# A change to a kernel

A Trainium2 kernel in raw Bass. Each change is traced through the code before it is run; then its result is given, and at the end why.

## The inputs

From the reference program:

~~~python
kernel_name = 'mk_xattn_ffn_d1_seqx_r8_50bb1d'
~~~

The reference program's inputs, by name, type and shape:

~~~text
x: float32 [64, 64, 256]
ctx_2048: float32 [64, 64, 256]
L0_xattn_q_w: float32 [256, 256]
L0_xattn_q_b: float32 [256]
L0_xattn_k_w: float32 [256, 256]
L0_xattn_k_b: float32 [256]
L0_xattn_v_w: float32 [256, 256]
L0_xattn_v_b: float32 [256]
L0_xattn_k_img_w: float32 [256, 256]
L0_xattn_k_img_b: float32 [256]
L0_xattn_v_img_w: float32 [256, 256]
L0_xattn_v_img_b: float32 [256]
L0_xattn_o_w: float32 [256, 256]
L0_xattn_o_b: float32 [256]
L0_xattn_norm_q_w: float32 [256]
L0_xattn_norm_k_w: float32 [256]
L0_xattn_norm_k_img_w: float32 [256]
L0_ffn_gate_w: float32 [8, 256]
L0_ffn_w1: float32 [8, 352, 256]
L0_ffn_w2: float32 [8, 256, 176]
~~~

## The kernel

This version passes the check below. Parts that the changes do not touch are left out, as marked.

~~~python
from contextlib import ExitStack
import numpy as np
import concourse.bass as bass
from concourse import mybir
ALU = mybir.AluOpType
ACT = mybir.ActivationFunctionType
AX = mybir.AxisListType
F32 = mybir.dt.float32
F32R = mybir.dt.float32r
F16 = mybir.dt.float16
BF16 = mybir.dt.bfloat16
I32 = mybir.dt.int32
U32 = mybir.dt.uint32
P = 128
B, L, D = 64, 64, 256
NH, HD = 16, 16
NE, FI = 8, 176
KC = D // P
NB = P // L
T = B * L
NT = T // P
NPAIR = NH // 2
NQ = NPAIR // KC
KX = D + HD
VW = HD + 1
IMG_LEN = 257
DG = D + NE
assert L <= IMG_LEN
REG = T + P
ROWS = NE * REG + P
ROW = D + 2
NSLOT = 72
RING = 12
YRING = 4
assert NSLOT * P >= 2 * T + NE * (P - 1) - P + 1 and NSLOT % RING == 0 and RING % YRING == 0
EW = 2 * KC * FI + 2 * D
FA, FB = P, FI - P
WS = NE * EW // NT
assert WS * NT == NE * EW
SKEW = 4
LAST = NT + 7
class Tile:
    def __init__(self, j, s):
        self.n = j * SKEW + s
        self.slot = s % SKEW
        self.par = s % 2
        self.quad = j + s // SKEW
        self.pair = j * 2 + s // 2
        self.live = not isinstance(j, int) or 0 <= self.n < NT
        self.twins = j * 2 + s // 2
def need(eng, sem, value):
    if isinstance(value, int) and value <= 0:
        return
    eng.wait_ge(sem, value)
def need_alone(eng, passed, sem, value):
    need(eng, sem, value)
    if not isinstance(value, int):
        eng.sem_inc(passed, 1)
def build(nc, x, ctx_t, w_proj, w_out, w_exp, w_gate, bias, norm_q, norm_k, out):
    sorted_rows = nc.dram_tensor("sorted_rows", (ROWS, ROW), F32, kind="Internal").ap()
    expert_out = nc.dram_tensor("expert_out", (2 * T, D), F32, kind="Internal").ap()
    with ExitStack() as stack:
        build_in(nc, stack, x, ctx_t, w_proj, w_out, w_exp, w_gate, bias, norm_q, norm_k, out,
                 sorted_rows, expert_out)
def build_in(nc, stack, x, ctx_t, w_proj, w_out, w_exp, w_gate, bias, norm_q, norm_k, out,
             sorted_rows, expert_out):
    def sb(name, shape, dt):
        return stack.enter_context(nc.sbuf_tensor(name, shape, dt))
    def sem(name):
        return stack.enter_context(nc.semaphore(name))
    bank = stack.enter_context(nc.psum_tensor("bank", [P, 8, 512], F32))
# ... lines 72 to 74 left out
    ones_b = sb("ones_b", [P, P], BF16)
    head_of = sb("head_of", [P, NPAIR, P], BF16)
    expert_no = sb("expert_no", [P, NE], F32)
    slot_no = sb("slot_no", [1, NSLOT], F32)
# ... lines 79 to 110 left out
    ms_eps = sb("ms_eps", [P, 2, 2], F32)
    r_qk = sb("r_qk", [P, 2, 2], F32)
    v_sb = sb("v_sb", [P, 2, 2, NPAIR, VW], F32)
    v_bd = sb("v_bd", [P, 2, NB, 2, NPAIR * VW], F32)
    qp = sb("qp", [P, 2, NQ, 2, KC, NB, L], F16)
    q_hl = sb("q_hl", [P, 2, D], F16)
    late = sb("late", [P, 4096], F32)
    qn = late[:, 0:D]
    kn = late[:, D:D + 2 * 2 * KX].rearrange("p (b x) -> p b x", b=2)
    kp = late[:, D + 4 * KX:D + 4 * KX + 4 * 2 * P].bitcast(F16).rearrange(
        "p (u n b c q l) -> p u n b c q l", u=2, n=2, b=NB, c=KC, q=2)
    neg_max = sb("neg_max", [P, 2, P], BF16)
    neg_max_t = sb("neg_max_t", [P, 2, P], BF16)
    probs = sb("probs", [P, 2, NB * NPAIR * L], F32)
    wp_f = probs[:, :, :].rearrange("p a b -> p (a b)")
    r_sum = sb("r_sum", [P, 2, NH], F32)
# ... lines 127 to 158 left out
    def words(t, pattern):
        return t.rearrange(pattern)
# ... lines 161 to 179 left out
    def flat(t):
        return t.rearrange("p q l -> p (q l)")
    def k_parts(t, part):
        return kp[:, t.par, part].rearrange("p b c q l -> p (c q) b l")
# ... lines 184 to 195 left out
    dve_setup = sem("dve_setup")
# ... lines 197 to 201 left out
    names = """ln1_stats ln1_mean ln1_veps ln1_rstd ln1_shift xn_ready x_transposed xt_h_ready xt_l_ready
        ct_h_ready ct_ready k_projected projected v_ready q_squared k_squared qk_veps qk_rstd qn_ready kn_ready
        k_transposed k_h_ready k_l_ready q_transposed q_h_ready q_l_ready max_scored max_found neg_hi_ready neg_max_ready
        neg_max_transposed neg_max_t_ready scored probs_ready weighed sum_inverted att_ready
        att_transposed at_h_ready at_l_ready o_projected x1_ready ln2_stats ln2_mean ln2_veps
        ln2_rstd row_ready row2_ready x_gate_ready logit_ready we_h_ready we_ready ids_set""".split()
    S = {n: sem(n) for n in names}
    pair_names = "tops no_ready gap_ready choice_ready e_gap_ready routed place_ready filled_new place_sel place_sum place_set weight_set1 weight_set2 weight_set3".split()
    R = {n: sem(n) for n in pair_names}
# ... lines 211 to 215 left out
    F = {n: sem(n) for n in names2}
# ... lines 217 to 220 left out
    qp_bank = bank[:, 1, :]
    kv_bank = bank[:, 2, :]
    kq_bank = bank[:, 3, :]
    score_bank = bank[:, 4:6, :].rearrange("p a b -> p (a b)")
# ... lines 225 to 228 left out
    SETUP_POOL = 21
    SETUP_POOL_FIRST = 6
    SETUP_DVE = 15
    SETUP_DVE_QK = 13
    SETUP_DVE_ONES = 8
    WQK = 2 * KC * D
    def send_pads(eng, first):
        eng.wait_ge(plan, 1)
        for e in range(first, NE, 2):
            at = eng.value_load(pad_at[0:1, e:e + 1], min_val=0, max_val=NE * REG)
            eng.dma_start(sorted_rows[bass.ds(at, P), :], pad_rows[:, :]).then_inc(pads_sent, 16)
    @block.sync
    def _(sp):
# ... lines 242 to 255 left out
        def load_ctx(t):
            need_alone(sp, sp_passed, S["ct_ready"], t.n - 1)
            sp.dma_start(ctx_in[:, t.par, :], ctx_t[bass.ds(t.n * P, P), :]).then_inc(ctx_loaded[t.par], 16)
        def load_weights(t):
            need_alone(sp, sp_passed, S["we_ready"], t.n - 1)
            sp.dma_start(we_f[:, t.par, :], w_exp[bass.ds(t.n * P, P), :]).then_inc(we_loaded[t.par], 16)
        def spread_q(t):
            need_alone(sp, sp_passed, S["q_l_ready"], t.n + 1)
            need_alone(sp, sp_passed, S["scored"], t.n - 1)
            if t.n == 0:
                sp.wait_ge(q_cleared, 1)
            for g in range(NQ):
                part = slice(g * 2 * HD, (g + 1) * 2 * HD)
                sp.dma_start(qp[part, t.par, g, :, :, :, :].rearrange("p n c b l -> p (n c b l)"),
                             q_hl[part, :, :].rearrange("p n x -> p (n x)")).then_inc(q_spread[t.par], 16)
        def spread_v(t):
            need_alone(sp, sp_passed, S["v_ready"], t.n + 1)
            need_alone(sp, sp_passed, S["weighed"], t.n - 1)
            for b in range(NB):
                for q in range(2):
                    sp.dma_start(v_bd[q * L:(q + 1) * L, t.par, b, q, :],
                                 v_sb[b * L:(b + 1) * L, t.par, q, :, :].rearrange("p g d -> p (g d)")
                                 ).then_inc(v_spread[t.par], 16)
# ... lines 279 to 298 left out
        def row_of(slot):
            return sp.value_load(slot_row[0:1, bass.ds(slot, 1)], min_val=0, max_val=NE * REG)
        def load_slot(r, at):
            sp.dma_start(hs[:, r, :], sorted_rows[bass.ds(at, P), :]).then_inc(hs_loaded[r], 16)
# ... lines 303 to 320 left out
    def _(pool):
        done = [0]
        def setup(ins):
            done[0] += 1
            ins.then_inc(pool_setup, 1)
        def after():
            pool.wait_ge(pool_setup, done[0])
        def ctx_lo(t):
            need_alone(pool, pool_passed, S["ct_h_ready"], t.n + 1)
            need_alone(pool, pool_passed, S["k_projected"], t.n - 1)
            src = ctx_in[:, t.par, :].rearrange("p (c n) -> p c n", c=KC)
            pool.tensor_tensor(ct_l[:, t.par, :, :], src, ct_h[:, t.par, :, :].bitcast(F32),
                               ALU.subtract).then_inc(S["ct_ready"], 1)
        def weights_lo(t):
            need_alone(pool, pool_passed, S["we_h_ready"], t.n + 1)
            cols = bass.ds(t.n * WS, WS)
            pool.tensor_tensor(we_l[:, cols], we_f[:, t.par, :], we_h[:, cols].bitcast(F32),
                               ALU.subtract).then_inc(S["we_ready"], 1)
        def inv_sqrt(t, out_, tmp, in_, scale, eps, ready, mid, done_):
            need_alone(pool, pool_passed, ready, t.n + 1)
            pool.tensor_scalar(tmp, in_, scale, eps, ALU.mult, ALU.add).then_inc(mid, 1)
            need_alone(pool, pool_passed, mid, t.n + 1)
            pool.tensor_tensor(out_, tmp, half_neg[:, 0:tmp.shape[1]], ALU.pow).then_inc(done_, 1)
        def ln1(t):
            need_alone(pool, pool_passed, S["xn_ready"], t.n - 1)
            inv_sqrt(t, rstd[:, t.slot, :], veps[:, t.slot, :], mean_var[:, t.par, 1:2], 1.0, 1e-5,
                     S["ln1_mean"], S["ln1_veps"], S["ln1_rstd"])
            need_alone(pool, pool_passed, S["ln1_rstd"], t.n + 1)
            pool.tensor_scalar(shift[:, t.par, :], mean_var[:, t.par, 0:1], rstd[:, t.slot, :], -1.0, ALU.mult, ALU.mult
                               ).then_inc(S["ln1_shift"], 1)
        def qk_rms(t):
            need_alone(pool, pool_passed, S["qn_ready"], t.n - 1)
            need_alone(pool, pool_passed, S["kn_ready"], t.n - 1)
            need_alone(pool, pool_passed, S["q_squared"], t.n + 1)
            inv_sqrt(t, r_qk[:, t.par, :], ms_eps[:, t.par, :], sumsq[:, t.par, :], 1.0 / D, 1e-6,
                     S["k_squared"], S["qk_veps"], S["qk_rstd"])
        def ln2(t):
            need_alone(pool, pool_passed, S["row_ready"], t.n - 1)
            inv_sqrt(t, rstd2[:, t.slot, :], veps2[:, t.par, :], mean_var2[:, t.par, 1:2], 1.0, 1e-5,
                     S["ln2_mean"], S["ln2_veps"], S["ln2_rstd"])
        def weights(a, b, pp):
            need_alone(pool, pool_passed, R["e_gap_ready"], (a.pair + 1) * 2)
            need_alone(pool, pool_passed, S["row2_ready"], b.n + 1)
            w = row[:, :, a.slot:a.slot + 2, D + 1:D + 2].rearrange("p k m d -> p k (m d)")
            pool.tensor_scalar(one_e[:, :], e_gap[:, pp, :], 1.0, 1.0, ALU.mult, ALU.add).then_inc(R["weight_set1"], 1)
            need_alone(pool, pool_passed, R["weight_set1"], a.pair + 1)
            pool.tensor_tensor(w[:, 0, :], one_e[:, :], one_neg[:, :], ALU.pow).then_inc(R["weight_set2"], 1)
            need_alone(pool, pool_passed, R["weight_set2"], a.pair + 1)
            pool.tensor_tensor(w[:, 1, :], e_gap[:, pp, :], w[:, 0, :], ALU.mult).then_inc(R["weight_set3"], 1)
        def set_ids(t):
            need_alone(pool, pool_passed, S["row2_ready"], t.n + 1)
            pool.tensor_copy(row[:, :, t.slot, D:D + 1].bitcast(I32), result_row[:, :, bass.ds(t.n, 1)]
                             ).then_inc(S["ids_set"], 1)
        def send(t, k):
            need_alone(pool, pool_passed, S["ids_set"], t.n + 1)
            need_alone(pool, pool_passed, R["place_set"], t.pair + 1)
            need_alone(pool, pool_passed, R["weight_set3"], t.pair + 1)
            pool.indirect_dma_start(
                sorted_rows, bass.IndirectOffsetOnAxis(ap=place_i[:, t.slot // 2, k, t.par:t.par + 1], axis=0),
                row[:, k, t.slot, :], None, bounds_check=ROWS - 1, oob_is_err=False
            ).then_inc(row_sent[k][t.slot], 16)
        def turn(j, s):
            if Tile(j, s + 1).live:
                ctx_lo(Tile(j, s + 1))
            if Tile(j, s - 7).live:
                send(Tile(j, s - 7), 1)
            if Tile(j, s).live:
                qk_rms(Tile(j, s))
            if s % 2 == 0 and Tile(j, s - 6).live:
                weights(Tile(j, s - 6), Tile(j, s - 5), (s - 6) // 2 % 2)
            if Tile(j, s - 6).live:
                set_ids(Tile(j, s - 6))
                send(Tile(j, s - 6), 0)
            if Tile(j, s - 3).live:
                ln2(Tile(j, s - 3))
            if Tile(j, s + 2).live:
                ln1(Tile(j, s + 2))
            if Tile(j, s).live:
                weights_lo(Tile(j, s))
        setup(pool.memset(ident[:, :], 0.0))
        setup(pool.memset(half_neg[:, :], -0.5))
        setup(pool.memset(one_neg[:, :], -1.0))
        setup(pool.iota(zero_one[:, 1:2], [[0, 1]], base=0, channel_multiplier=1,
                        allow_small_or_imprecise_dtypes=True))
        pool.wait_ge(pool_setup, 1)
        setup(pool.affine_select(out=ident[:, :], in_=ident[:, :], compare_op=ALU.not_equal, fill=1.0,
                                 base=0, pattern=[[-1, P]], channel_multiplier=1))
        setup(pool.memset(ones_b[:, :], 1.0))
        assert done[0] == SETUP_POOL_FIRST, done[0]
        setup(pool.memset(below[:, :], 0.0))
        setup(pool.memset(head_of[:, :, :], 0.0))
        setup(pool.memset(upto[:, :, :], 1.0))
        after()
        setup(pool.affine_select(out=below[:, :], in_=below[:, :], compare_op=ALU.is_ge, fill=1.0,
                                 base=0, pattern=[[-1, P]], channel_multiplier=1))
        setup(pool.affine_select(out=upto[:, :, :], in_=upto[:, :, :], compare_op=ALU.is_ge, fill=0.0,
                                 base=0, pattern=[[1, NE], [-1, NE]], channel_multiplier=0))
        ln1(Tile(0, 0))
        ln1(Tile(0, 1))
        ctx_lo(Tile(0, 0))
        for base in (0, -NH):
            after()
            v = head_of[0:2 * NH, :, :].rearrange("r g (q m) -> r g q m", q=2)
            setup(pool.affine_select(out=v, in_=v, compare_op=ALU.not_equal, fill=1.0, base=base,
                                     pattern=[[-2, NPAIR], [-1, 2], [0, L]], channel_multiplier=1))
        setup(pool.tensor_copy(ident_b[:, :], ident[:, :]))
        setup(pool.iota(expert_no[:, :], [[1, NE]], base=0, channel_multiplier=0,
                        allow_small_or_imprecise_dtypes=True))
        setup(pool.iota(slot_no[:, :], [[1, NSLOT]], base=0, channel_multiplier=0,
                        allow_small_or_imprecise_dtypes=True))
        setup(pool.iota(filled[:, :], [[REG, NE]], base=0, channel_multiplier=0,
                        allow_small_or_imprecise_dtypes=True))
        setup(pool.iota(region_no[:, :], [[REG, NE]], base=0, channel_multiplier=0,
                        allow_small_or_imprecise_dtypes=True))
        setup(pool.iota(result_row[:, :, :], [[1, 2], [2, NT]], base=0, channel_multiplier=2 * NT))
        setup(pool.memset(pad_rows[:, :], 0.0))
        after()
        setup(pool.iota(pad_rows[:, D:D + 1].bitcast(I32), [[0, 1]], base=2 * T, channel_multiplier=1))
        assert done[0] == SETUP_POOL, done[0]
        pool.memset(qp[:, :, :, :, :, :, :].rearrange("p u g n c b l -> p (u g n c b l)").bitcast(F32), 0.0
                    ).then_inc(q_cleared, 1)
        turns_sp(pool, turn)
        def send_y(j, r):
            need_alone(pool, pool_passed, F["y_ready"], j * RING + r + 1)
            pool.indirect_dma_start(
                expert_out, bass.IndirectOffsetOnAxis(ap=hs[:, r, D:D + 1].bitcast(U32), axis=0),
                y_sb[:, r % YRING, :], None, bounds_check=2 * T - 1, oob_is_err=False
            ).then_inc(y_sent[r % YRING], 16)
        for j in range(NSLOT // RING):
# ... lines 450 to 452 left out
    def _(act):
        def xt_hi(t):
            act.wait_ge(S["x_transposed"], t.n + 1)
            need(act, S["projected"], t.n - 1)
            act.copy(xt_h[:, t.par, :, :], tr_bank[:, 0:D].rearrange("p (c n) -> p c n", c=KC)
                     ).then_inc(S["xt_h_ready"], 1)
        def ln1_norm(t):
            act.wait_ge(S["ln1_shift"], t.n + 1)
            need(act, S["x_transposed"], t.n - 1)
            act.activation(xn[:, t.par, :], x1[:, t.at, :], ACT.Identity, bias=shift[:, t.par, :],
                           scale=rstd[:, t.slot, :]).then_inc(S["xn_ready"], 1)
        def k_hi(t):
            act.wait_ge(S["k_transposed"], t.n + 1)
            need(act, S["scored"], t.n - 1)
            act.copy(k_parts(t, 0), kq_bank.rearrange("p (x b l) -> p x b l", b=NB, l=L)
                     ).then_inc(S["k_h_ready"], 1)
        def q_hi(t):
            act.wait_ge(S["q_transposed"], t.n + 1)
            if t.n >= 1:
                act.wait_ge(q_spread[1 - t.par], (t.n + 1) // 2 * 16 * NQ)
            act.copy(q_hl[:, 0, :], kq_bank[:, 0:D]).then_inc(S["q_h_ready"], 1)
        def ctx_hi(t):
            act.wait_ge(ctx_loaded[t.par], (t.twins + 1) * 16)
            need(act, S["k_projected"], t.n - 1)
            act.copy(ct_h[:, t.par, :, :], ctx_in[:, t.par, :].rearrange("p (c n) -> p c n", c=KC)
                     ).then_inc(S["ct_h_ready"], 1)
        def weights_hi(t):
            act.wait_ge(we_loaded[t.par], (t.twins + 1) * 16)
            act.copy(we_h[:, bass.ds(t.n * WS, WS)], we_f[:, t.par, :]).then_inc(S["we_h_ready"], 1)
        def row_copy(t):
            act.wait_ge(S["row_ready"], t.n + 1)
            if t.quads_ok:
                act.wait_ge(row_sent[1][t.slot], t.quad * 16)
            act.copy(row[:, 1, t.slot, 0:D], row[:, 0, t.slot, 0:D]).then_inc(S["row2_ready"], 1)
        def neg_max_rows(t):
            act.wait_ge(S["neg_max_transposed"], t.n + 1)
            need(act, S["scored"], t.n - 1)
            act.copy(neg_max_t[:, t.par, :], mo_bank[:, 0:P // 2].bitcast(BF16)
                     ).then_inc(S["neg_max_t_ready"], 1)
        def k_square(t):
            act.wait_ge(S["k_projected"], t.n + 1)
            need(act, S["k_squared"], t.n)
            need(act, S["qk_veps"], t.n - 1)
            act.activation(square[:, 1, :], kv_bank[:, 0:D], ACT.Square,
                           accum_out=sumsq[:, t.par, 1:2]).then_inc(S["k_squared"], 1)
        def q_square(t):
            act.wait_ge(S["projected"], t.n + 1)
            need(act, S["q_squared"], t.n)
            act.activation(square[:, 0, :], qp_bank[:, 0:D], ACT.Square,
                           accum_out=sumsq[:, t.par, 0:1]).then_inc(S["q_squared"], 1)
        def v_copy(t):
            act.wait_ge(S["k_projected"], t.n + 1)
            if t.twins_ok:
                act.wait_ge(v_spread[t.par], t.twins * 64)
            else:
                act.wait_ge(dve_setup, SETUP_DVE)
            act.copy(v_sb[:, t.par, :, :, 0:HD],
                     kv_bank[:, D:2 * D].rearrange("p (q g d) -> p q g d", q=2, g=NPAIR)
                     ).then_inc(S["v_ready"], 1)
        def att_hi(t):
            act.wait_ge(S["att_transposed"], t.n + 1)
            need(act, S["o_projected"], t.n - 1)
            act.copy(at_h[:, t.par, :, :], av_bank[:, 0:D].rearrange("p (c n) -> p c n", c=KC)
                     ).then_inc(S["at_h_ready"], 1)
        def softmax_exp(t):
            act.wait_ge(S["scored"], t.n + 1)
            need(act, S["weighed"], t.n - 1)
            act.activation(probs[:, t.par, :], score_bank, ACT.Exp).then_inc(S["probs_ready"], 1)
        def k_scale(t):
            act.wait_ge(S["qk_rstd"], t.n + 1)
            need(act, S["k_transposed"], t.n - 1)
            dst = kn[:, t.par, :].rearrange("p (q x) -> p q x", q=2)[:, :, 0:D].rearrange(
                "p q (g r d) -> p q g r d", g=NPAIR, r=2)[:, :, :, 0, :]
            act.activation(dst, kv_bank[:, 0:D].rearrange("p (g q d) -> p q g d", g=NPAIR, q=2), ACT.Copy,
                           scale=r_qk[:, t.par, 1:2]).then_inc(S["kn_ready"], 1)
        def gap_exp(a, b, pp):
            act.wait_ge(R["gap_ready"], a.pair + 1)
            act.wait_ge(S["ln2_rstd"], b.n + 1)
            for m, t in enumerate((a, b)):
                act.activation(e_gap[:, pp, m:m + 1], gap[:, pp, m:m + 1], ACT.Exp, scale=rstd2[:, t.slot, :]
                               ).then_inc(R["e_gap_ready"], 1)
        def turn(j, s):
            def tile(lag):
                t = Tile(j, s - lag)
                static = isinstance(j, int)
                t.twins_ok = not static or t.n >= 2
                t.quads_ok = not static or t.n >= 4
                t.at = t.n if static else bass.ds(t.n, 1)
                return t
            if tile(1).live:
                k_hi(tile(1))
            if tile(0).live:
                xt_hi(tile(0))
            if tile(-1).live:
                ln1_norm(tile(-1))
            if tile(-1).live:
                ctx_hi(tile(-1))
            if tile(1).live:
                q_hi(tile(1))
            if tile(2).live:
                neg_max_rows(tile(2))
            if tile(0).live:
                k_square(tile(0))
            if tile(0).live:
                q_square(tile(0))
            if tile(3).live:
                att_hi(tile(3))
            if tile(0).live:
                v_copy(tile(0))
            if tile(0).live:
                weights_hi(tile(0))
                k_scale(tile(0))
            if tile(2).live:
                softmax_exp(tile(2))
            if tile(4).live:
                row_copy(tile(4))
            if s % 2 == 1 and tile(5).live:
                gap_exp(tile(5), tile(4), (s - 5) // 2 % 2)
        def split_hi(n):
            act.wait_ge(w_loaded[n], 16)
            act.copy(wp_h[:, 2 * n:2 * n + 2, :, 0:D], wp_f[:, n * WQK:(n + 1) * WQK].rearrange(
                "p (m c n) -> p m c n", m=2, c=KC)).then_inc(w_hi_ready, 1)
        t = Tile(0, 0)
        t.at = 0
        split_hi(0)
        ctx_hi(t)
        act.wait_ge(bias_loaded, 16)
        act.wait_ge(bias_cleared, 1)
        act.copy(bias_hl[0:2, :, 0:D], bias_f).then_inc(bias_parts_ready, 1)
        act.wait_ge(pool_setup, SETUP_POOL_FIRST)
        act.activation(bias_f, bias_f, ACT.Copy, scale=zero_one[:, 1:2]).then_inc(bias_parts_ready, 1)
        ln1_norm(t)
        split_hi(1)
        turns_sp(act, turn)
        send_pads(act, 1)
        def hst_hi(m, p):
            act.wait_ge(F["h2_transposed"], m + 1)
            need(act, F["gate_up"], m - 1)
            act.copy(hst_h[:, p, :, :], bank[:, p, 0:D].rearrange("p (c n) -> p c n", c=KC)
                     ).then_inc(F["h2_h_ready"], 1)
        def silu(m, p):
            act.wait_ge(F["gate_up"], m + 1)
            need(act, F["act_ready"], m - 1)
            act.activation(silu_g[:, p, :], bank[:, 2 + p, 0:FI], ACT.Silu).then_inc(F["silu_ready"], 1)
        def au_hi(m, p):
            act.wait_ge(F["act_transposed"], m + 1)
            need(act, F["y_done"], m - 1)
            act.copy(au_h[:, p, :, :], bank[:, 4 + p, 0:2 * P].rearrange("p (n m) -> p n m", n=2)
                     ).then_inc(F["au_h_ready"], 1)
        def y_copy(m, r, reuse, q):
            act.wait_ge(F["y_done"], m + 1)
            if reuse is not None:
                act.wait_ge(y_sent[r], reuse)
            act.copy(y_sb[:, r, :], bank[:, 6 + q, 0:D]).then_inc(F["y_ready"], 1)
        def turn2(j, r, static):
            i = j * RING + r
            if not static or i < NSLOT:
                hst_hi(i, r % 2)
            if not static or 0 <= i - 1 < NSLOT:
                silu(i - 1, (r - 1) % 2)
            if not static or 0 <= i - 2 < NSLOT:
                au_hi(i - 2, r % 2)
            if not static or 0 <= i - 3 < NSLOT:
                m = i - 3
                turnsback = (j * (RING // YRING) + (r - 3) // YRING) * 16
                y_copy(m, (r - 3) % YRING, turnsback if not static or m >= YRING else None, (r - 3) % 2)
        slots(act, turn2)
        ov = out.rearrange("(t p) d -> p t d", p=P)
# ... lines 621 to 624 left out
    def _(dve):
        done = [0]
        def setup(ins):
            done[0] += 1
            ins.then_inc(dve_setup, 1)
        def after():
            dve.wait_ge(dve_setup, done[0])
# ... lines 632 to 644 left out
        def centre_gate():
            dve.wait_ge(gate_w_loaded, 16)
            dve.wait_ge(mean_ready, 1)
            dve.tensor_tensor(gate_c[:, :, :], gate_w, mo_bank[:, mean_cols].unsqueeze(1).to_broadcast([P, KC, NE]),
                              ALU.subtract).then_inc(gate_centred, 1)
            dve.wait_ge(gate_centred, 1)
            for c in range(KC):
                dve.tensor_scalar(gate_b[:, c, :], gate_c[:, c, :], o_bias[:, c:c + 1], float(D), ALU.mult, ALU.mult
                                  ).then_inc(gate_centred, 1)
            split_gate(0, gate_c[:, :, :])
        def split_gate(m, w):
            setup(dve.tensor_copy(wp_h[:, m, :, gate_cols], w))
            after()
            setup(dve.tensor_tensor(wp_l[:, m, :, gate_cols], w, wp_h[:, m, :, gate_cols].bitcast(F32), ALU.subtract))
        def fold_gate():
            dve.wait_ge(fold_ready, 1)
            o_gate, o_hl = mo_bank[0:2, o_cols], bias_hl[0:2, 3, gate_cols]
            dve.tensor_scalar(gate_o[:, :], o_gate, zero_one[:, 1:2], None, ALU.mult).then_inc(gate_done, 1)
            dve.tensor_copy(o_hl, o_gate).then_inc(gate_done, 1)
            fold = mo_bank[:, fold_cols].rearrange("p (c e) -> p c e", c=KC)
            dve.tensor_copy(wp_h[:, 3, :, gate_cols], fold).then_inc(gate_done, 1)
            dve.wait_ge(gate_done, 3)
            dve.scalar_tensor_tensor(o_hl, o_hl.bitcast(F32), zero_one[:, 0:1], gate_o[:, :], ALU.mult, ALU.add
                                     ).then_inc(gate_done, 1)
            dve.tensor_tensor(wp_l[:, 3, :, gate_cols], fold, wp_h[:, 3, :, gate_cols].bitcast(F32), ALU.subtract
                              ).then_inc(gate_done, 1)
        def split_lo(n):
            dve.wait_ge(w_hi_ready, n + 1)
            setup(dve.tensor_tensor(wp_l[:, 2 * n:2 * n + 2, :, 0:D],
                                    wp_f[:, n * WQK:(n + 1) * WQK].rearrange("p (m c n) -> p m c n", m=2, c=KC),
                                    wp_h[:, 2 * n:2 * n + 2, :, 0:D].bitcast(F32), ALU.subtract))
        def split_biases():
            dve.wait_ge(pool_setup, SETUP_POOL_FIRST)
            setup(dve.tensor_scalar(zero_one[:, 0:1], zero_one[:, 1:2], -2.0, 1.0, ALU.mult, ALU.add))
            after()
            dve.wait_ge(bias_parts_ready, 2)
            setup(dve.scalar_tensor_tensor(bias_h4, bias_h4.bitcast(F32), zero_one[:, 0:1], bias_f, ALU.mult, ALU.add))
        def join_norms():
            dve.wait_ge(norms_loaded, 32)
            setup(dve.scalar_tensor_tensor(qk_norm[:, :], qk_norm[:, :], HD ** -0.5, k_norm, ALU.mult, ALU.mult))
        def ln1_stats(t, loaded):
            if loaded is not None:
                dve.wait_ge(loaded, 32 if loaded is x_rest else 16)
            dve.bn_stats(stats[:, t.par, :], x1[:, t.at, :]).then_inc(S["ln1_stats"], 1)
        def ln1_mean(t):
            need(dve, S["xn_ready"], t.n - 1)
            need_alone(dve, dve_passed, S["ln1_stats"], t.n + 1)
            dve.bn_aggr(mean_var[:, t.par, :], stats[:, t.par, :]).then_inc(S["ln1_mean"], 1)
        def xt_lo(t):
            dve.wait_ge(S["xt_h_ready"], t.n + 1)
            need(dve, S["projected"], t.n - 1)
            dve.tensor_tensor(xt_l[:, t.par, :, :], tr_bank[:, 0:D].rearrange("p (c n) -> p c n", c=KC),
                              xt_h[:, t.par, :, :].bitcast(F32), ALU.subtract).then_inc(S["xt_l_ready"], 1)
        def k_lo(t):
            dve.wait_ge(S["k_h_ready"], t.n + 1)
            need(dve, S["scored"], t.n - 1)
            dve.tensor_tensor(k_parts(t, 1), kq_bank.rearrange("p (x b l) -> p x b l", b=NB, l=L), k_parts(t, 0), ALU.subtract).then_inc(S["k_l_ready"], 1)
        def q_lo(t):
            dve.wait_ge(S["q_h_ready"], t.n + 1)
            dve.tensor_tensor(q_hl[:, 1, :], kq_bank[:, 0:D], q_hl[:, 0, :], ALU.subtract
                              ).then_inc(S["q_l_ready"], 1)
        def find_max(t):
            dve.wait_ge(S["max_scored"], t.n + 1)
            dve.tensor_reduce(row_max, score_bank.rearrange("p (h k) -> p h k", h=NH),
                              AX.X, ALU.max).then_inc(S["max_found"], 1)
        def neg_max_hi(t):
            dve.wait_ge(S["max_found"], t.n + 1)
            need(dve, S["neg_max_transposed"], t.n - 1)
            dve.tensor_scalar(neg_max[:, t.par, 0:NH], row_max, -1.0, None, ALU.mult
                              ).then_inc(S["neg_hi_ready"], 1)
        def neg_max_lo(t):
            dve.wait_ge(S["neg_hi_ready"], t.n + 1)
            dve.scalar_tensor_tensor(neg_max[:, t.par, NH:2 * NH], row_max, -1.0,
                                     neg_max[:, t.par, 0:NH], ALU.mult, ALU.subtract
                                     ).then_inc(S["neg_max_ready"], 1)
        def invert_sums(t):
            dve.wait_ge(S["weighed"], t.n + 1)
            v = av_bank[:, 0:NH * VW].rearrange("p (h d) -> p h d", h=NH)
            dve.reciprocal(r_sum[:, t.par, :], v[:, :, HD:VW].rearrange("p h d -> p (h d)")).then_inc(S["sum_inverted"], 1)
        def normalise(t):
            v = av_bank[:, 0:NH * VW].rearrange("p (h d) -> p h d", h=NH)
            dve.wait_ge(S["sum_inverted"], t.n + 1)
            need(dve, S["att_transposed"], t.n - 1)
            dve.tensor_tensor(att[:, t.par, :, :], v[:, :, 0:HD],
                              r_sum[:, t.par, :].unsqueeze(2).to_broadcast([P, NH, HD]), ALU.mult
                              ).then_inc(S["att_ready"], 1)
        def att_lo(t):
            dve.wait_ge(S["at_h_ready"], t.n + 1)
            need(dve, S["o_projected"], t.n - 1)
            dve.tensor_tensor(at_l[:, t.par, :, :], av_bank[:, 0:D].rearrange("p (c n) -> p c n", c=KC),
                              at_h[:, t.par, :, :].bitcast(F32), ALU.subtract).then_inc(S["at_l_ready"], 1)
        def q_scale(t):
            dve.wait_ge(S["qk_rstd"], t.n + 1)
            need(dve, S["q_transposed"], t.n)
            dve.scalar_tensor_tensor(qn, qp_bank[:, 0:D], r_qk[:, t.par, 0:1], qk_norm[:, :], ALU.mult, ALU.mult).then_inc(S["qn_ready"], 1)
        def gate_of_x(t):
            dve.wait_ge(S["q_squared"], t.n + 1)
            dve.tensor_scalar(x_gate[:, t.slot, :], qp_bank[:, gate_cols], veps[:, t.slot, :], rstd[:, t.slot, :],
                              ALU.mult, ALU.mult).then_inc(S["x_gate_ready"], 1)
        def residual(t):
            dve.wait_ge(S["o_projected"], t.n + 1)
            dve.tensor_tensor(x1[:, t.at, :], mo_bank[:, 0:D], x1[:, t.at, :], ALU.add).then_inc(S["x1_ready"], 1)
            dve.tensor_tensor(logit[:, t.par, :], mo_bank[:, gate_cols], x_gate[:, t.slot, :], ALU.add
                              ).then_inc(S["logit_ready"], 1)
            need_alone(dve, dve_passed, S["x1_ready"], t.n + 1)
            dve.bn_stats(stats2[:, t.par, :], x1[:, t.at, :]).then_inc(S["ln2_stats"], 1)
            need(dve, S["row_ready"], t.n - 1)
            need_alone(dve, dve_passed, S["ln2_stats"], t.n + 1)
            dve.bn_aggr(mean_var2[:, t.par, :], stats2[:, t.par, :]).then_inc(S["ln2_mean"], 1)
        def ln2_norm(t):
            dve.wait_ge(S["ln2_rstd"], t.n + 1)
            if t.quads_ok:
                dve.wait_ge(row_sent[0][t.slot], t.quad * 16)
            dve.tensor_scalar(row[:, 0, t.slot, 0:D], x1[:, t.at, :], mean_var2[:, t.par, 0:1], rstd2[:, t.slot, :],
                              ALU.subtract, ALU.mult).then_inc(S["row_ready"], 1)
        def choose(a, b, pp):
            if a.first:
                dve.wait_ge(pool_setup, SETUP_POOL)
            need_alone(dve, dve_passed, S["logit_ready"], b.n + 1)
            for m in range(2):
                dve.max(top8[:, m, :], logit[:, m, :]).then_inc(R["tops"], 1)
            need_alone(dve, dve_passed, R["tops"], (a.pair + 1) * 2)
            for m in range(2):
                dve.max_index(top8_no[:, m, :], top8[:, m, :], logit[:, m, :]).then_inc(R["no_ready"], 1)
            dve.tensor_tensor(gap[:, pp, :], top8[:, :, 1], top8[:, :, 0], ALU.subtract).then_inc(R["gap_ready"], 1)
            dve.wait_ge(R["no_ready"], a.pair * 3 + 2)
            dve.tensor_copy(top_no[:, :, :], top8_no[:, :, 0:2]).then_inc(R["no_ready"], 1)
            dve.wait_ge(R["no_ready"], a.pair * 3 + 3)
            for k in range(2):
                dve.tensor_tensor(chosen[:, pp, k, :, :], expert_no[:, :].unsqueeze(1).to_broadcast([P, 2, NE]),
                                  top_no[:, :, k:k + 1].to_broadcast([P, 2, NE]), ALU.is_equal
                                  ).then_inc(R["choice_ready"], 1)
            dve.wait_ge(R["choice_ready"], a.pair * 3 + 2)
            dve.tensor_tensor(chosen_b[:, pp, :, :], chosen[:, pp, 0, :, :], chosen[:, pp, 1, :, :], ALU.add
                              ).then_inc(R["choice_ready"], 1)
        def route(a, b, pp):
            dve.wait_ge(R["routed"], a.pair + 1)
            counts = tr_bank[:, count_cols]
            dve.tensor_tensor(place[:, :, :], counts[:, 0:2 * NE].rearrange("p (m e) -> p m e", m=2),
                              filled[:, :].unsqueeze(1).to_broadcast([P, 2, NE]), ALU.add
                              ).then_inc(R["place_ready"], 1)
            dve.wait_ge(R["place_ready"], a.pair + 1)
            dve.tensor_tensor(filled[:, :], filled[:, :], counts[:, 2 * NE:3 * NE], ALU.add
                              ).then_inc(R["filled_new"], 1)
            dve.tensor_tensor(place_of[:, :, :, :], chosen[:, pp, :, :, :],
                              place[:, :, :].unsqueeze(1).to_broadcast([P, 2, 2, NE]), ALU.mult
                              ).then_inc(R["place_sel"], 1)
            dve.wait_ge(R["place_sel"], a.pair + 1)
            dve.tensor_reduce(place_f[:, :, :], place_of[:, :, :, :], AX.X, ALU.add).then_inc(R["place_sum"], 1)
            dve.wait_ge(R["place_sum"], a.pair + 1)
            if a.sent is not None:
                for sent in row_sent:
                    dve.wait_ge(sent[a.slot], a.sent)
                    dve.wait_ge(sent[b.slot], a.sent)
            dve.tensor_copy(place_i[:, pp, :, :], place_f[:, :, :]).then_inc(R["place_set"], 1)
        def turn(j, s):
            def tile(lag):
                t = Tile(j, s - lag)
                static = isinstance(j, int)
                t.twins_ok = not static or t.n >= 2
                t.quads_ok = not static or t.n >= 4
                t.at = t.n if static else bass.ds(t.n, 1)
                t.sent = t.quad * 16 if t.quads_ok else None
                return t
            ahead = tile(-2) if tile(-2).live else None
            if tile(1).live:
                k_lo(tile(1))
            if tile(0).live:
                xt_lo(tile(0))
            if isinstance(j, int) and j == s == 0:
                rest_of_setup()
            if tile(2).live:
                find_max(tile(2))
                neg_max_hi(tile(2))
            if tile(3).live:
                invert_sums(tile(3))
            if tile(2).live:
                neg_max_lo(tile(2))
            if tile(1).live:
                q_lo(tile(1))
            if tile(3).live:
                normalise(tile(3))
            if ahead:
                n = j * SKEW + s + 2 if isinstance(j, int) else None
                ln1_stats(ahead, {2: x_second, 8: x_third, 9: x_rest}.get(n))
                ln1_mean(ahead)
            if tile(4).live:
                ln2_norm(tile(4))
            if tile(3).live:
                att_lo(tile(3))
            if s % 2 == 1 and tile(5).live:
                a = tile(5)
                a.first = isinstance(j, int) and a.n == 0
                choose(a, tile(4), (s - 5) // 2 % 2)
            if s % 2 == 0 and tile(6).live:
                route(tile(6), tile(5), (s - 6) // 2 % 2)
            if isinstance(j, int) and j == s == 0:
                fold_gate()
            if tile(0).live:
                gate_of_x(tile(0))
                q_scale(tile(0))
            if tile(3).live:
                residual(tile(3))
        for n in range(2):
            t = Tile(0, n)
            t.at = n
            ln1_stats(t, x_first)
            ln1_mean(t)
        centre_gate()
        split_lo(0)
        split_biases()
        assert done[0] == SETUP_DVE_QK, done[0]
        def rest_of_setup():
            join_norms()
            split_lo(1)
            assert done[0] == SETUP_DVE, done[0]
        turns_sp(dve, turn)
        steps = [0]
        def step(ins):
            steps[0] += 1
            ins.then_inc(plan, 1)
        def stepped():
            dve.wait_ge(plan, steps[0])
        dve.wait_ge(R["filled_new"], NT // 2)
        step(dve.tensor_copy(pad_at[:, :], filled[0:1, :]))
        dve.wait_ge(S["weighed"], NT)
        step(dve.memset(act_u[:, :, FI:2 * P], 0.0))
        step(dve.scalar_tensor_tensor(count_i[:, :], filled[0:1, :], float(P - 1), region_no[:, :],
                                      ALU.add, ALU.subtract))
        stepped()
        step(dve.tensor_scalar(tiles_i[:, :], count_i[:, :], 7, None, ALU.arith_shift_right))
        stepped()
        step(dve.tensor_copy(tiles[:, :], tiles_i[:, :]))
        stepped()
        step(dve.tensor_tensor(cum_of[:, :, :], upto[:, :, :], tiles[:, :].unsqueeze(1).to_broadcast([1, NE, NE]),
                               ALU.mult))
        step(dve.tensor_scalar(cum[:, 1, :], tiles[:, :], -float(P), float(REG), ALU.mult, ALU.add))
        stepped()
        step(dve.tensor_reduce(cum[:, 0, :], cum_of[:, :, :], AX.X, ALU.add))
        stepped()
        step(dve.tensor_tensor(past[:, :, :], slot_no[:, :].unsqueeze(2).to_broadcast([1, NSLOT, NE]),
                               cum[:, 0, :].unsqueeze(1).to_broadcast([1, NSLOT, NE]), ALU.is_ge))
        stepped()
        step(dve.tensor_tensor(past_n[:, :, :], past[:, :, :],
                               cum[:, 1, :].unsqueeze(1).to_broadcast([1, NSLOT, NE]), ALU.mult))
        step(dve.tensor_reduce(slot_e[:, 0, :], past[:, :, :], AX.X, ALU.add))
        stepped()
        step(dve.tensor_reduce(slot_e[:, 1, :], past_n[:, :, :], AX.X, ALU.add))
        step(dve.tensor_scalar(slot_w[:, :], slot_e[:, 0, :], float(NE - 1), float(EW), ALU.min, ALU.mult))
        stepped()
        step(dve.scalar_tensor_tensor(slot_e[:, 2, :], slot_no[:, :], float(P), slot_e[:, 1, :], ALU.mult, ALU.add))
        stepped()
        step(dve.tensor_scalar(slot_row[:, :], slot_e[:, 2, :], float(NE * REG), None, ALU.min))
        assert steps[0] == PLAN, steps[0]
        def hst_lo(m, p):
            dve.wait_ge(F["h2_h_ready"], m + 1)
            need(dve, F["gate_up"], m - 1)
            dve.tensor_tensor(hst_l[:, p, :, :], bank[:, p, 0:D].rearrange("p (c n) -> p c n", c=KC),
                              hst_h[:, p, :, :].bitcast(F32), ALU.subtract).then_inc(F["h2_l_ready"], 1)
        def gate_mult(m, p, r):
            dve.wait_ge(F["silu_ready"], m + 1)
            need(dve, F["act_transposed"], m - 1)
            weight = hs[:, r, D + 1:D + 2]
            dve.scalar_tensor_tensor(act_u[:, p, 0:FA], silu_g[:, p, 0:FA], weight, bank[:, 2 + p, FI:FI + FA],
                                     ALU.mult, ALU.mult)
            twice = [P, 2, FB]
            dve.scalar_tensor_tensor(act_u[:, p, P:2 * P].rearrange("p (u n) -> p u n", u=2)[:, :, 0:FB],
                                     silu_g[:, p, FA:FI].unsqueeze(1).to_broadcast(twice), weight,
                                     bank[:, 2 + p, FI + FA:2 * FI].unsqueeze(1).to_broadcast(twice),
                                     ALU.mult, ALU.mult).then_inc(F["act_ready"], 1)
        def au_lo(m, p):
            dve.wait_ge(F["au_h_ready"], m + 1)
            need(dve, F["y_done"], m - 1)
            low = slice(P // 2, P)
            dve.tensor_tensor(au_l[:, p, 0, :], bank[:, 4 + p, 0:P], au_h[:, p, 0, :].bitcast(F32), ALU.subtract)
            dve.tensor_tensor(au_h[low, p, 1, :], bank[low, 4 + p, P:2 * P], au_h[low, p, 1, :].bitcast(F32), ALU.subtract
                              ).then_inc(F["au_l_ready"], 1)
        def turn2(j, r, static):
            i = j * RING + r
            if not static or i < NSLOT:
                hst_lo(i, r % 2)
            if not static or 0 <= i - 1 < NSLOT:
                gate_mult(i - 1, (r - 1) % 2, (r - 1) % RING)
            if not static or 0 <= i - 2 < NSLOT:
                au_lo(i - 2, r % 2)
# ... lines 930 to 937 left out
    def _(pe):
        pe.wait_ge(pool_setup, SETUP_POOL_FIRST)
        QM, KM, VM, OM = range(4)
        def three(dst, a_h, a_l, b_h, b_l, start, stop):
            pe.matmul(dst, a_h, b_h, start=start, stop=False)
            pe.matmul(dst, a_h, b_l, start=False, stop=False)
            return pe.matmul(dst, a_l, b_h, start=False, stop=stop)
        def project(dst, a_h, a_l, m, cols):
            for c in range(KC):
                three(dst, a_h[:, c, :], a_l[:, c, :], wp_h[:, m, c, 0:cols], wp_l[:, m, c, 0:cols], c == 0, False)
            return pe.matmul(dst, ones_row[:, :], bias_hl[:, m, 0:cols], start=False, stop=True)
        def tr_x(t):
            pe.wait_ge(S["xn_ready"], t.n + 1)
            need(pe, S["xt_l_ready"], t.n)
            if t.slot % 2 == 1:
                need(pe, R["filled_new"], t.pair - 2)
                need(pe, R["place_ready"], t.pair - 2)
            for c in range(KC):
                ins = pe.transpose(tr_bank[:, c * P:(c + 1) * P], xn[:, t.par, c * P:(c + 1) * P], ident[:, :])
            ins.then_inc(S["x_transposed"], 1)
        def tr_k(t):
            pe.wait_ge(S["kn_ready"], t.n + 1)
            need(pe, S["q_l_ready"], t.n)
            for c in range(KC):
                for q in range(2):
                    at = (c * 2 + q) * P
                    ins = pe.transpose(kq_bank[:, at:at + P], kn[:, t.par, q * D + c * P:q * D + (c + 1) * P], ident[:, :])
            ins.then_inc(S["k_transposed"], 1)
        def tr_q(t):
            pe.wait_ge(S["qn_ready"], t.n + 1)
            pe.wait_ge(S["k_l_ready"], t.n + 1)
            for c in range(KC):
                ins = pe.transpose(kq_bank[:, c * P:(c + 1) * P], qn[:, c * P:(c + 1) * P], ident[:, :])
            ins.then_inc(S["q_transposed"], 1)
# ... lines 972 to 985 left out
        def weigh(t):
            pe.wait_ge(S["probs_ready"], t.n + 1)
            pe.wait_ge(v_spread[t.par], (t.twins + 1) * 64)
            need(pe, S["at_l_ready"], t.n)
            for g in range(NPAIR):
                for b in range(NB):
                    at = (b * NPAIR + g) * L
                    ins = pe.matmul(av_bank[b * L:(b + 1) * L, g * 2 * VW:(g + 1) * 2 * VW],
                                    probs[:, t.par, at:at + L],
                                    v_bd[:, t.par, b, :, g * VW:(g + 1) * VW], start=True, stop=True)
            ins.then_inc(S["weighed"], 1)
        def project_kv(t):
            pe.wait_ge(S["ct_ready"], t.n + 1)
            need(pe, S["kn_ready"], t.n)
            need(pe, S["v_ready"], t.n)
            if t.first:
                pe.wait_ge(dve_setup, SETUP_DVE)
            project(kv_bank[:, 0:2 * D].rearrange("p (m d) -> p m d", m=2), ct_h[:, t.par], ct_l[:, t.par],
                    slice(KM, VM + 1), D).then_inc(S["k_projected"], 1)
        def project_q(t):
            need(pe, S["qn_ready"], t.n)
            need(pe, S["x_gate_ready"], t.n)
            if t.first:
                pe.wait_ge(dve_setup, SETUP_DVE_QK)
            pe.wait_ge(S["xt_h_ready"], t.n + 1)
            pe.wait_ge(S["xt_l_ready"], t.n + 1)
            project(qp_bank[:, 0:DG], xt_h[:, t.par], xt_l[:, t.par], QM, DG).then_inc(S["projected"], 1)
        def tr_max(t):
            pe.wait_ge(S["neg_max_ready"], t.n + 1)
            need(pe, S["x1_ready"], t.n - 1)
            need(pe, S["logit_ready"], t.n - 1)
            if t.first:
                pe.wait_ge(gate_done, 5)
            pe.transpose(mo_bank[:, 0:P // 2].bitcast(BF16), neg_max[:, t.par, :], ident_b[:, :]
                         ).then_inc(S["neg_max_transposed"], 1)
        def tr_att(t):
            pe.wait_ge(S["att_ready"], t.n + 1)
            for c in range(KC):
                ins = pe.transpose(av_bank[:, c * P:(c + 1) * P],
                                   att[:, t.par, c * 8:(c + 1) * 8, :].rearrange("p h d -> p (h d)"), ident[:, :])
            ins.then_inc(S["att_transposed"], 1)
        def score(t):
# ... lines 1028 to 1030 left out
            for b in range(NB):
                for c in range(KC):
                    dst = score_bank[:, (b * KC + c) * NQ * L:(b * KC + c + 1) * NQ * L]
                    k_h, k_l = (flat(kp[:, t.par, n, b, c, :, :]) for n in range(2))
                    q_h, q_l = (qp[:, t.par, :, n, c, b, :] for n in range(2))
                    pe.matmul(dst, k_h, q_h, start=True, stop=False)
                    pe.matmul(dst, k_h, q_l, start=False, stop=False)
                    pe.matmul(dst, k_l, q_h, start=False, stop=False)
                    for gh in range(NQ // 2):
                        ins = pe.matmul(dst[:, gh * P:(gh + 1) * P], head_of[:, (b * KC + c) * NQ // 2 + gh, :],
                                        neg_max_t[:, t.par, :], start=False, stop=gh == NQ // 2 - 1)
            ins.then_inc(S["scored"], 1)
        def project_out(t):
            pe.wait_ge(S["at_h_ready"], t.n + 1)
            pe.wait_ge(S["at_l_ready"], t.n + 1)
            if t.max_read is not None:
                pe.wait_ge(S["neg_max_t_ready"], t.max_read)
            project(mo_bank[:, 0:DG], at_h[:, t.par], at_l[:, t.par], OM, DG).then_inc(S["o_projected"], 1)
        def gate_mean():
            pe.wait_ge(gate_w_loaded, 16)
            pe.wait_ge(dve_setup, SETUP_DVE_ONES)
            for c in range(KC):
                ins = pe.matmul(mo_bank[:, mean_cols], ones_row_f[:, :], gate_w[:, c, :], start=c == 0, stop=c == KC - 1)
            ins.then_inc(mean_ready, 1)
        def gate_fold():
            pe.wait_ge(wo_loaded, 16)
            pe.wait_ge(gate_centred, 1 + KC)
            fold = mo_bank[:, fold_cols]
            for c in range(KC):
                for n in range(KC):
                    pe.matmul(fold[:, c * NE:(c + 1) * NE], wo_in[:, n, c * P:(c + 1) * P], gate_c[:, n, :],
                              start=n == 0, stop=n == KC - 1)
            for n in range(KC):
                ins = pe.matmul(mo_bank[:, o_cols], ones_row_f[:, :], gate_b[:, n, :], start=n == 0, stop=n == KC - 1)
            ins.then_inc(fold_ready, 1)
# ... lines 1066 to 1080 left out
            def tile(lag):
                return Tile(j, s - lag)
            def seen(value):
                return min(value, NT) if static else value
# ... lines 1085 to 1126 left out
        def tr_hs(m, p, j, r):
            pe.wait_ge(hs_loaded[r], (j + 1) * 16)
            for c in range(KC):
                ins = pe.transpose(bank[:, p, c * P:(c + 1) * P], hs[:, r, c * P:(c + 1) * P], ident[:, :])
            ins.then_inc(F["h2_transposed"], 1)
        def weights_of(m):
            return pe.value_load(slot_w[0:1, bass.ds(m, 1)], min_val=0, max_val=(NE - 1) * EW)
        def gate_up(m, p, w):
            pe.wait_ge(F["h2_l_ready"], m + 1)
            for c in range(KC):
                w_h, w_l = (t[:, c * 2 * FI:][:, bass.ds(w, 2 * FI)] for t in (we_h, we_l))
                ins = three(bank[:, 2 + p, 0:2 * FI], hst_h[:, p, c, :], hst_l[:, p, c, :], w_h, w_l, c == 0, c == KC - 1)
            ins.then_inc(F["gate_up"], 1)
        def tr_act(m, p):
            pe.wait_ge(F["act_ready"], m + 1)
            pe.transpose(bank[:, 4 + p, 0:P], act_u[:, p, 0:P], ident[:, :])
            pe.transpose(bank[:, 4 + p, P:2 * P], act_u[:, p, P:2 * P], ident[:, :]).then_inc(F["act_transposed"], 1)
        def down(m, p, w, last):
            pe.wait_ge(F["au_l_ready"], m + 1)
            if last:
                pe.wait_ge(F["y_ready"], m - 1)
            (w_h, w_l), (v_h, v_l) = ([t[:, 2 * KC * FI + n * D:][:, bass.ds(w, D)] for t in (we_h, we_l)] for n in range(2))
            y = bank[:, 6 + p, 0:D]
            three(y, au_h[:, p, 0, :], au_l[:, p, 0, :], w_h, w_l, True, False)
            pe.matmul(y, au_h[:, p, 1, :], v_h, start=False, stop=False)
            pe.matmul(y, au_h[:, p, 1, :], v_l, start=False, stop=True).then_inc(F["y_done"], 1)
# ... lines 1153 to 1172 left out
PLAN = 15
def turns_sp(eng, turn):
    for i in range(LAST):
        turn(i // SKEW, i % SKEW)
def slots(eng, turn):
    for i in range(NSLOT + 3):
        turn(i // RING, i % RING, True)
def kernel(**inputs):
    import concourse.bacc as bacc
    from concourse.bass_utils import run_bass_kernel_spmd
    def get(name):
        return np.ascontiguousarray(inputs[name])
    def weight(name):
        return get(name).T.reshape(KC, P, D).transpose(1, 0, 2)
    v_order = np.arange(D).reshape(NPAIR, 2, HD).transpose(1, 0, 2).reshape(D)
    w_v = weight("L0_xattn_v_img_w")[:, :, v_order]
    w_proj = np.stack([weight("L0_xattn_q_w"), weight("L0_xattn_k_img_w"), w_v, weight("L0_xattn_o_w")], 1)
# ... lines 1190 to 1214 left out
    args = [nc.dram_tensor(n, a.shape, mybir.dt.from_np(a.dtype), kind="ExternalInput").ap()
            for n, a in arrays.items()]
    out = nc.dram_tensor("out", (T, D), F32, kind="ExternalOutput").ap()
# ... lines 1218 to 1221 left out
~~~

## The check

Each version is built for the chip and then run in the instruction-level simulator with its race detector on. The run must end, and the outputs must be finite and agree with the reference within bounds. A version can fail by a data race, a semaphore race, a deadlock, NaN or inf, wrong values, a read of memory that it has not written, or a refusal by the build. The simulator fills memory that was never written with NaN and refuses most reads of bytes that still belong to an earlier tile.

## Change 1, to the kernel above

~~~diff
--- before.py
+++ after.py
@@ -386,6 +386,8 @@
                 send(Tile(j, s - 7), 1)
             if Tile(j, s).live:
                 qk_rms(Tile(j, s))
+            if Tile(j, s + 2).live:
+                ln1(Tile(j, s + 2))
             if s % 2 == 0 and Tile(j, s - 6).live:
                 weights(Tile(j, s - 6), Tile(j, s - 5), (s - 6) // 2 % 2)
             if Tile(j, s - 6).live:
@@ -393,8 +395,6 @@
                 send(Tile(j, s - 6), 0)
             if Tile(j, s - 3).live:
                 ln2(Tile(j, s - 3))
-            if Tile(j, s + 2).live:
-                ln1(Tile(j, s + 2))
             if Tile(j, s).live:
                 weights_lo(Tile(j, s))
         setup(pool.memset(ident[:, :], 0.0))
@@ -518,13 +518,6 @@
             act.wait_ge(S["scored"], t.n + 1)
             need(act, S["weighed"], t.n - 1)
             act.activation(probs[:, t.par, :], score_bank, ACT.Exp).then_inc(S["probs_ready"], 1)
-        def k_scale(t):
-            act.wait_ge(S["qk_rstd"], t.n + 1)
-            need(act, S["k_transposed"], t.n - 1)
-            dst = kn[:, t.par, :].rearrange("p (q x) -> p q x", q=2)[:, :, 0:D].rearrange(
-                "p q (g r d) -> p q g r d", g=NPAIR, r=2)[:, :, :, 0, :]
-            act.activation(dst, kv_bank[:, 0:D].rearrange("p (g q d) -> p q g d", g=NPAIR, q=2), ACT.Copy,
-                           scale=r_qk[:, t.par, 1:2]).then_inc(S["kn_ready"], 1)
         def gap_exp(a, b, pp):
             act.wait_ge(R["gap_ready"], a.pair + 1)
             act.wait_ge(S["ln2_rstd"], b.n + 1)
@@ -561,7 +554,6 @@
                 v_copy(tile(0))
             if tile(0).live:
                 weights_hi(tile(0))
-                k_scale(tile(0))
             if tile(2).live:
                 softmax_exp(tile(2))
             if tile(4).live:
@@ -733,6 +725,13 @@
             need(dve, S["o_projected"], t.n - 1)
             dve.tensor_tensor(at_l[:, t.par, :, :], av_bank[:, 0:D].rearrange("p (c n) -> p c n", c=KC),
                               at_h[:, t.par, :, :].bitcast(F32), ALU.subtract).then_inc(S["at_l_ready"], 1)
+        def k_scale(t):
+            dve.wait_ge(S["qk_rstd"], t.n + 1)
+            need(dve, S["k_transposed"], t.n - 1)
+            dst = kn[:, t.par, :].rearrange("p (q x) -> p q x", q=2)[:, :, 0:D].rearrange(
+                "p q (g r d) -> p q g r d", g=NPAIR, r=2)[:, :, :, 0, :]
+            dve.tensor_scalar(dst, kv_bank[:, 0:D].rearrange("p (g q d) -> p q g d", g=NPAIR, q=2),
+                              r_qk[:, t.par, 1:2], None, ALU.mult).then_inc(S["kn_ready"], 1)
         def q_scale(t):
             dve.wait_ge(S["qk_rstd"], t.n + 1)
             need(dve, S["q_transposed"], t.n)
@@ -842,6 +841,7 @@
                 fold_gate()
             if tile(0).live:
                 gate_of_x(tile(0))
+                k_scale(tile(0))
                 q_scale(tile(0))
             if tile(3).live:
                 residual(tile(3))
~~~

### Trace

1. Hunks.
- Pool `turn`: `ln1(Tile(j, s + 2))` moves up to just after `qk_rms`, ahead of `weights`, `set_ids`, `send(.., 0)` and `ln2`. It touches `veps`, `rstd` (by slot), `shift`, `mean_var` (by parity) and the `ln1_*` semaphores.
- ScalarE: `k_scale` and its call after `weights_hi` are removed.
- VectorE: `k_scale` is added as a `tensor_scalar`. It reads `kv_bank[:, 0:D]` (bank 2) and `r_qk[:, t.par, 1:2]`, writes `kn` and increments `kn_ready`. It is called between `gate_of_x` and `q_scale`.

2. Operands of the new instruction. It has one PSUM tensor input, an fp32 `[P,1]` SBUF pointer scalar and an fp32 SBUF output. Both patterns are `p q g d` with counts 2, 8, 16, three free dims. The Trainium skill ("PSUM — Partial Sum Buffer") allows VectorE one tensor input from PSUM and does not count pointer scalars. `r_qk` is written by `qk_rms` with `qk_rstd`, and the wait `S["qk_rstd"], t.n + 1` is kept. The product equals the old Copy with `scale`.

3. Waits that leave ScalarE with the block: `qk_rstd >= n+1` and `k_transposed >= n-1`. The next `k_square(n+1)` overwrites `sumsq` of the other parity and has its own `need(act, S["qk_veps"], t.n - 1)`. `q_square(n+1)` follows it on the queue, behind that wait. `k_hi` waits on `k_transposed` itself, so neither lost wait was guarding a ScalarE write.

4. Bank 2 now has two engines reading it. In turn n ScalarE runs `k_square(n)` on columns 0:256, `q_square(n)` on bank 1, `att_hi(n-3)`, then `v_copy(n)` on `kv_bank[:, D:2 * D]`, columns 256:512. Before the change `k_scale` followed `v_copy` on the same engine. Now VectorE reads columns 0:256 on all 128 partitions. The same PSUM page states that two different engines on one bank and quadrant collide, ScalarE read against VectorE read included, even at disjoint columns.

5. Is `k_scale(n)` ordered after `k_square(n)`? `qk_rms` passes `S["k_squared"]` as `ready` to `inv_sqrt`, and `qk_rstd` reaches n+1 only afterwards. That pair is closed, as is the pair with the `project_kv(n)` matmuls, through `k_projected`.

6. Is `k_scale(n)` ordered against `v_copy(n)`? `qk_rstd >= n+1` implies only `k_squared` and `q_squared` at n+1, and both instructions precede `v_copy` on ScalarE. The other VectorE waits in turn n are checked next.
- n = 0: `xt_lo` waits `xt_h_ready >= 1`. Then come the setup waits, `x_second` and `xn_ready >= 1` for the tile ahead, `fold_ready`, and `gate_of_x` on `q_squared >= 1`. All ScalarE producers among these precede `v_copy(0)`.
- n = 10: `k_h_ready >= 10`, `xt_h_ready >= 11`, `q_h_ready >= 10`, `xn_ready >= 11` and `at_h_ready >= 8` come from `k_hi`, `xt_hi`, `q_hi`, `ln1_norm` and `att_hi`, all earlier than `v_copy(10)`. The wait `weighed >= 8` concerns tile 7.
- n = 31: the same lags apply, and no VectorE function names `v_ready`.
In the other direction, `v_copy(n)` waits on `k_projected >= n+1` and on `v_spread` (or `dve_setup` for n < 2), never on `kn_ready`. Nothing orders the two reads of bank 2.

7. The writer of the next tile: `project_kv(n+1)` has `need(pe, S["kn_ready"], t.n)` and `need(pe, S["v_ready"], t.n)`, so it follows both readers. Overwriting `kn` of parity p needs `tr_k(n-2)` done, which `k_transposed >= n-1` gives. `qk_rms(n+2)` rewrites `r_qk` behind `kn_ready >= n+1`. `kn_ready` still has a single producer, counting 1 to 32 in tile order.

8. The earlier `ln1(n+2)` in Pool turn n waits `xn_ready >= n+1`, from `ln1_norm(n)` in ScalarE turn n-1, and `ln1_mean >= n+3`, from VectorE turn n. Does VectorE need later Pool work of turn n before `ln1_mean(ahead)`? The preceding calls (`k_lo`, `xt_lo`, `find_max`, `neg_max_hi`, `invert_sums`, `neg_max_lo`, `q_lo`, `normalise`) depend on tiles n and older through TensorE. The Pool inputs behind those are `ln1(n)`, `qk_rms(n-1)` and the like from earlier turns. `ln2(n-3)` is consumed by `ln2_norm` in turn n+1. No cycle appears in the printed lines. The TensorE `turn` is left out.

9. Buffer reuse by `ln1(n+2)`. It writes `veps` and `rstd` at slot (n+2)%4, last read by `gate_of_x(n-2)`. That read precedes `q_scale(n-2)` on VectorE, and `qk_rms(n)` waits `qn_ready >= n-1` just ahead of the moved call. `shift` of parity n was read by `ln1_norm(n)`, which `xn_ready >= n+1` covers. The Pool hunk holds.

10. Can the VectorE `k_scale` deadlock? It stands beside `q_scale`, which already waits on the same `qk_rstd` value. `k_transposed >= n-1` is implied by `k_lo(n-1)` at the head of the turn.

11. Forecast. The operands are legal, the values are unchanged and no hang shows. The one fault is the unordered pair from step 6: ScalarE `v_copy(n)` and VectorE `k_scale(n)` on PSUM bank 2. The ordering is missing for every tile from tile 0 on, so the race detector is expected to report a bank conflict. The remaining doubt is whether it counts two reads at disjoint columns, which the Trainium skill does not say of the simulator.

Verdict before the run: it fails with a data race (chance of passing: 17 in 100).

### Result

The version failed with a data race.

~~~text
PsumBankConflict: PSUM bank conflict (core 0): DVE READ(bank) and the earlier Activation READ(bank) both use PSUM bank 2, partitions 0-31, and nothing orders them: the earlier instruction is Activation instruction #12 and engine DVE is only synchronized with Activation instructions through #11.
Prior Instruction I-3398 : ACT TensorCopy wait:S[dve_setup]>=15 out=[dt.float32@v_sb_set:[[544, 128], [17, 16], [1, 16]]] in=[dt.float32@bank_set+1280:[[4096, 128], [1, 256]]]  update:S[v_ready]++1
Current Instruction I-5673 : DVE TensorScalarPtr wait:S[qk_rstd]>=1 out=[dt.float32@late_set+256:[[4096, 128], [272, 2], [32, 8], [1, 16]]] in=[dt.float32@bank_set+1024:[[4096, 128], [16, 2], [32, 8], [1, 16]], dt.float32@r_qk_set+1:[[4, 128], [1, 1]]] op0=AluOpType.mult reverse0=False op1=AluOpType.bypass reverse1=False apply_transpose=False is_tensor_scalar_addr=False is_scalar_tensor_tensor=False is_tensor_tensor_scan=False negate_second_output=False  update:S[kn_ready]++1
  F
~~~

## Trying a fix

Step 6 found it: the prior instruction I-3398 is `v_copy(0)`, Activation #12, and I-5673 is `k_scale(0)`. `qk_rstd` orders DVE only through #11, so `k_scale` must itself wait for `v_ready` at n+1.

~~~diff
--- before.py
+++ after.py
@@ -727,4 +727,5 @@
                               at_h[:, t.par, :, :].bitcast(F32), ALU.subtract).then_inc(S["at_l_ready"], 1)
         def k_scale(t):
+            dve.wait_ge(S["v_ready"], t.n + 1)
             dve.wait_ge(S["qk_rstd"], t.n + 1)
             need(dve, S["k_transposed"], t.n - 1)
~~~

Each `v_copy(n)` now finishes before VectorE reads bank 2, and `project_kv(n+1)` still follows both. The new wait should close no cycle: `v_copy(n)` needs `k_projected`, an older `v_spread`, or `dve_setup`, which `rest_of_setup` completes earlier in turn 0; `att_hi(n-3)` ahead of it needs `normalise`, also earlier. `v_ready` has one producer in order. A second fault in left-out lines is the remaining risk, and a small one. Chance of passing: 90 in 100.

The patched version passed the check.

The run confirms that the `v_ready` wait closes the reported pair and that no further fault showed; the patched version was not run on a chip. It cures the fault and keeps both moves. It gives up any overlap of `k_scale(n)` with `v_copy(n)`, which one bank forbids anyway, and holds `q_scale(n)` behind it. A wait in `v_copy` for `kn_ready` at n+1 is another place, untested.

## Why change 1 failed

The deciding rule comes from the Trainium skill ("PSUM — Partial Sum Buffer"): two engines may not use one bank and quadrant at once, read against read and disjoint columns included.

In the original kernel `k_scale` followed `v_copy` on ScalarE, so until the next `project_kv` only one engine read the bank.

By the same page, a chip would raise `PSUM_COLLISION` and could return wrong data whenever the two reads overlap in time (not run).

The trace in hindsight. Steps 4 and 6 decided it, and both hold. The message names for tile 0 the pair that step 6 found.

It settles the doubt of step 11: the detector counts two reads at disjoint columns. The patched version keeps the moved `ln1` and passes, so that move raised no fault in the simulator; it was not run on a chip.

Step 8 rested partly on the left-out TensorE `turn`, as it said. The message shows only tile 0; for later tiles the missing order rests on the code read in step 6.

To carry over. When a PSUM access moves from one engine to another, list every access that any other engine makes to that bank and quadrant, other columns and plain reads included, and find a semaphore chain between each of them and the moved instruction. An ordering that came only from sharing a queue is lost in the move.
